# A change to a kernel

A Trainium2 kernel in raw Bass. Each change is traced through the code before it is run; then its result is given, and at the end why.

## The inputs

From the reference program:

~~~python
kernel_name = 'mk_lm_tower_d4_tok_ids512_r4_c3bbda'
~~~

The reference program's inputs, by name, type and shape:

~~~text
x: int32 [64, 128]
L0_tok_emb_table: float32 [44, 128]
L0_attn_w_qkv: float32 [384, 128]
L0_attn_w_out: float32 [128, 128]
L0_attn_b_out: float32 [128]
L0_ffn_w1: float32 [8, 128, 256]
L0_ffn_b1: float32 [8, 256]
L0_ffn_w2: float32 [8, 256, 128]
L0_ffn_b2: float32 [8, 128]
L0_ffn_wg: float32 [128, 8]
L0_ffn_bg: float32 [8]
L1_attn_keys: float32 [8, 512, 128]
L1_attn_values: float32 [8, 512, 128]
L1_attn_Wqk: float32 [128, 128]
L1_attn_Wv: float32 [128, 128]
L1_attn_Wout: float32 [128, 128]
L1_attn_b_out: float32 [128]
L1_attn_rotations: float32 [16, 4, 64]
L1_ffn_W_gate: float32 [128, 16]
L1_ffn_W1: float32 [16, 128, 256]
L1_ffn_W2: float32 [16, 256, 128]
L2_attn_wq: complex64 [8, 16, 16]
L2_attn_wk: complex64 [8, 16, 16]
L2_attn_wv: complex64 [8, 16, 16]
L2_attn_w1: complex64 [128, 128]
L2_attn_w2: complex64 [128, 128]
L2_attn_gn_scale: float32 [128]
L2_attn_gn_bias: float32 [128]
L2_ffn_Wr: float32 [128, 8]
L2_ffn_br: float32 [8]
L2_ffn_W1: float32 [8, 128, 512]
L2_ffn_b1: float32 [8, 512]
L2_ffn_W2: float32 [8, 512, 128]
L2_ffn_b2: float32 [8, 128]
L3_attn_W_qkv: float32 [128, 256]
L3_attn_gn_qkv_scale: float32 [256]
L3_attn_gn_qkv_bias: float32 [256]
L3_attn_rel_emb: float32 [32, 511]
L3_attn_gn_out_scale: float32 [128]
L3_attn_gn_out_bias: float32 [128]
L3_ffn_router_w: float32 [128, 8]
L3_ffn_router_b: float32 [8]
L3_ffn_gate_up_proj: float32 [8, 128, 512]
L3_ffn_gate_up_proj_bias: float32 [8, 512]
L3_ffn_down_proj: float32 [8, 256, 128]
L3_ffn_down_proj_bias: float32 [8, 128]
~~~

## The kernel

This version passes the check below. Parts that the changes do not touch are left out, as marked.

~~~python
from contextlib import ExitStack
import numpy as np
import concourse.bass as bass
from concourse import mybir
ALU = mybir.AluOpType
ACT = mybir.ActivationFunctionType
AX = mybir.AxisListType.X
F32 = mybir.dt.float32
BF16 = mybir.dt.bfloat16
I32 = mybir.dt.int32
U32 = mybir.dt.uint32
P = 128
SEQS = 64
G = 4
GROUPS = SEQS // G
N = G * P
HEADS = 8
# ... lines 18 to 24 left out
    def sb(self, name, shape, dt=F32):
        return self.stack.enter_context(self.nc.sbuf_tensor(f"{self.tag}_{name}", shape, dt))
# ... lines 27 to 35 left out
class Chain:
    def __init__(self, eng, sem, i, per):
        self.eng, self.sem, self.base, self.per, self.k = eng, sem, i * per, per, 0
        self.told, self.gates = [], 0
    def done(self, ins):
        self.k += 1
        ins.then_inc(self.sem, 1)
    def tell(self, ins, sem, value):
        ins.then_inc(sem, 1)
        self.told.append((sem, value))
    def settle(self):
        self.eng.wait_ge(self.sem, self.base + self.k)
        for sem, value in self.told:
            self.eng.wait_ge(sem, value)
        self.told = []
    def gate(self, cells):
        self.settle()
        self.done(self.eng.memset(cells[0:1, self.gates:self.gates + 1], 0.0))
        self.gates += 1
    def close(self):
        assert self.k == self.per, (self.k, self.per)
def bc(ap, shape):
    return ap.to_broadcast(shape)
class Front:
    DVE_STEPS = 9
    def __init__(self, nc, s, stack, tag, bank=0):
# ... lines 62 to 76 left out
        self.own = q.sem("ln_own")
    def dve(self, eng, i):
        v = self.nc.vector
        h = self.s.h
        c = Chain(eng, self.own, i, self.DVE_STEPS)
# ... lines 82 to 87 left out
        c.tell(v.tensor_scalar(self.veps[:, :], self.mv[:, :, 1], LN_EPS, None, ALU.add), self.veps_ready, i + 1)
        eng.wait_ge(self.rstd_ready, i + 1)
        eng.wait_ge(self.turned, i * G)
        for b in range(G):
            c.tell(v.tensor_scalar(self.xn[:, b, :], h[:, bass.ds(i * G + b, 1), :].rearrange("p a d -> p (a d)"),
# ... lines 93 to 95 left out
    def pool(self, eng, i):
        eng.wait_ge(self.veps_ready, i + 1)
        self.nc.gpsimd.tensor_tensor(self.rstd[:, :], self.veps[:, :], self.s.minus_half[:, 0:G],
# ... lines 99 to 114 left out
def build_constants(nc, s, stack):
# ... lines 116 to 118 left out
    s.minus_half = q.sb("minus_half", [P, 64])
    s.ramp_row = q.sb("ramp_row", [P, P])
# ... lines 121 to 126 left out
    with nc.Block() as block:
        @block.gpsimd
        def _(eng):
            nc.gpsimd.memset(s.ident[:, :], 0.0).then_inc(zeroed, 1)
            nc.gpsimd.memset(s.minus_half[:, :], -0.5).then_inc(made, 1)
# ... lines 132 to 138 left out
        def _(eng):
            eng.wait_ge(ramps, 2)
            nc.vector.tensor_copy(s.ramp_row[:, :], ramp_i[:, :]).then_inc(made, 1)
# ... lines 142 to 145 left out
def phase_embed(nc, s, a):
    with ExitStack() as stack:
# ... lines 148 to 155 left out
        after = q.sb("after", [SEQS, P])
# ... lines 157 to 166 left out
        loaded, own, seg_done, seg_stored = q.sem("loaded"), q.sem("own"), q.sem("seg_done"), q.sem("seg_stored")
        wide, hot, table_ready, embedded, copied = (q.sem("wide"), q.sem("hot"), q.sem("table_ready"),
                                                    q.sem("embedded"), q.sem("copied"))
        with nc.Block() as block:
            @block.sync
            def _(eng):
# ... lines 173 to 178 left out
                with eng.Fori(0, s.groups) as i:
                    eng.wait_ge(hot, i * 2)
# ... lines 181 to 185 left out
            def _(eng):
                v = nc.vector
                c = Chain(eng, own, 0, 19)
                eng.wait_ge(loaded, 48)
                c.done(v.tensor_copy(tok[:, :], tok_i[:, :]))
                c.tell(v.tensor_scalar(table[:, :], table[:, :], float(np.sqrt(np.float32(P))), None, ALU.mult), table_ready, 1)
# ... lines 192 to 219 left out
                c.tell(v.tensor_tensor_scan(seg[:, :], ones[:, :], change[:, :], 0.0, ALU.mult, ALU.add), seg_done, 1)
                c.close()
                with eng.Fori(0, s.groups) as i:
                    eng.wait_ge(wide, i * 32 + 32)
                    eng.wait_ge(embedded, i * G)
                    v.tensor_tensor(hot_tok[:, :], tok_wide[:, :], bc(s.ramp_col[:, 0:1], [P, N]),
                                    ALU.is_equal).then_inc(hot, 1)
                    v.tensor_tensor(hot_seg[:, :], seg_wide[:, :], bc(s.ramp_col[:, 0:1], [P, N]),
                                    ALU.is_equal).then_inc(hot, 1)
            @block.tensor
            def _(eng):
                eng.wait_ge(table_ready, 1)
                with eng.Fori(0, s.groups) as i:
                    eng.wait_ge(hot, i * 2 + 2)
# ... lines 234 to 245 left out
def load_moe(nc, s, a, stack, tags):
    s.moe = {}
    with nc.Block() as block:
        todo = []
        for tag in tags:
            spec = MOES[tag]
            q = Pool(nc, stack, tag)
            E, F, HF = spec["experts"], spec["wide"], spec["hidden"]
# ... lines 254 to 257 left out
            m.loaded = nc.alloc_semaphore(tag + "_loaded")
# ... lines 259 to 274 left out
        def _(eng):
            for dst, src, sem in todo:
                eng.dma_start(dst, src).then_inc(sem, 16)
# ... lines 278 to 288 left out
def phase_moe(nc, s, tag):
# ... lines 290 to 294 left out
    UNITS = E * NF
    with ExitStack() as stack:
# ... lines 297 to 313 left out
        biases_done, own = q.sem("biases_done"), q.sem("own")
        if glu:
# ... lines 316 to 319 left out
            sig_ready, gate_ready, prepared = q.sem("sig_ready"), q.sem("gate_ready"), q.sem("prepared")
        steps = {"relu": 19, "gelu": 20, "top1": 12, "glu": 19}[kind]
        with nc.Block() as block:
# ... lines 323 to 328 left out
            def _(eng):
                t = nc.tensor
                eng.wait_ge(m.loaded, 16 * m.loads)
                def first(i, k):
                    if k >= len(LANES):
                        if glu:
                            e, c = divmod(k - len(LANES), NF)
# ... lines 336 to 341 left out
                    e, c = divmod(k, NF)
# ... lines 343 to 386 left out
            def _(eng):
                act = nc.scalar.activation
                if glu:
                    eng.wait_ge(prepared, 2)
# ... lines 391 to 422 left out
            def _(eng):
                v = nc.vector
                eng.wait_ge(m.loaded, 16 * m.loads)
                if glu:
                    v.tensor_scalar(b1_sig[:, :, :], m.b1[:, :, :], 1.702, None, ALU.mult).then_inc(prepared, 1)
                    v.tensor_scalar(b1_up[:, :, :], m.b1[:, :, :], 1.0, None, ALU.add).then_inc(prepared, 1)
                    eng.wait_ge(prepared, 2)
                f.dve(eng, 0)
                with eng.Fori(0, s.groups) as i:
                    c = Chain(eng, own, i, steps)
                    rams = s.ramp_row[:, 0:E].unsqueeze(1)
                    def route():
                        eng.wait_ge(routed, i + 1)
                        scores = s.ps[1][:, 0:G * E].rearrange("p (a e) -> p a e", a=G)
                        if biased:
                            c.done(v.tensor_tensor(logits[:, :, :], scores, bc(m.router_b[:, :].unsqueeze(1), [P, G, E]),
                                                   ALU.add))
                        else:
                            c.done(v.tensor_reduce(peak[:, :], scores, AX, ALU.max))
                            c.settle()
                            c.tell(v.tensor_tensor(shifted[:, :, :], scores, bc(peak[:, :].unsqueeze(2), [P, G, E]),
# ... lines 444 to 449 left out
                            c.done(v.tensor_tensor(logits[:, :, :], shifted[:, :, :],
                                                   bc(total[:, :].unsqueeze(2), [P, G, E]), ALU.mult))
# ... lines 452 to 459 left out
                        if kind in ("relu", "glu"):
                            c.tell(v.tensor_tensor(gates[:, 0, :], top[:, :, 1], top[:, :, 0],
# ... lines 462 to 471 left out
                        if kind == "top1":
                            c.tell(v.tensor_tensor(combine[:, :, :], bc(rams, [P, G, E]),
                                                   bc(index[:, :, 0:1], [P, G, E]), ALU.is_equal), picked, i + 1)
                            c.settle()
                            return
                        for k in range(2):
                            c.done(v.tensor_tensor(pick[:, k, :, :], bc(rams, [P, G, E]),
                                                   bc(index[:, :, k:k + 1], [P, G, E]), ALU.is_equal))
                        c.settle()
                        for k in range(2):
                            c.done(v.tensor_tensor(pick[:, k, :, :], pick[:, k, :, :],
                                                   bc(gates[:, k, :].unsqueeze(2), [P, G, E]), ALU.mult))
                        c.settle()
                        c.tell(v.tensor_tensor(combine[:, :, :], pick[:, 0, :, :], pick[:, 1, :, :],
# ... lines 486 to 549 left out
def phase_nystrom(nc, s, a):
    M = 64
    ITERS = 6
    K = HEADS // 2
    R = G * K
# ... lines 555 to 557 left out
    with ExitStack() as stack:
# ... lines 559 to 563 left out
        two = q.sb("two", [P, M])
# ... lines 565 to 575 left out
        am = q.sb("am", [P, R, M])
# ... lines 577 to 597 left out
        loaded, zeroed, prepared, two_steps = q.sem("loaded"), q.sem("zeroed"), q.sem("prepared"), q.sem("two_steps")
# ... lines 599 to 602 left out
        exp3, exp2, exp1, own, own_early = q.sem("exp3"), q.sem("exp2"), q.sem("exp1"), q.sem("own"), q.sem("own_early")
        am_ready, am_turned, aT_ready, cols_ready, sums_turned = (q.sem("am_ready"), q.sem("am_turned"), q.sem("aT_ready"),
# ... lines 605 to 613 left out
        FAR = [5, 6, 7, 0]
        E1_ORDER = [1, 2, 3, 0]
        with nc.Block() as block:
# ... lines 617 to 630 left out
            def _(eng):
                t = nc.tensor
                eng.wait_ge(prepared, 2)
# ... lines 634 to 646 left out
                with eng.Fori(0, s.groups) as i:
# ... lines 648 to 662 left out
                    eng.wait_ge(am_ready, i * 2 + 2)
                    carry_wait(nc, s, 5)
                    for k in range(R):
                        mm = t.transpose(s.ps[FAR[k // K]][0:M, (k % K) * P:(k % K + 1) * P], am[:, k, :], s.ident[:, :])
# ... lines 667 to 742 left out
            def _(eng):
# ... lines 744 to 753 left out
                with eng.Fori(0, s.groups) as i:
# ... lines 755 to 758 left out
                    for b in range(G):
                        eng.wait_ge(shifted2, i * G + b + 1)
                        act(am[:, b * K:(b + 1) * K, :], am[:, b * K:(b + 1) * K, :], ACT.Exp).then_inc(exp2, 1)
# ... lines 762 to 770 left out
                    for n in range(2 * G):
                        eng.wait_ge(e_turned, i * 2 * G + n + 1)
                        b = E1_ORDER[n] if n < G else n - G
                        dst, bank = (e1T, s.ps[1 + b]) if n < G else (e3T, s.ps[FAR[b]])
                        act(dst[:, b * K:(b + 1) * K, :].rearrange("p k n -> p (k n)"), bank[:, :],
# ... lines 776 to 796 left out
            def _(eng):
                v = nc.vector
                v.memset(ones[:, :], 1.0).then_inc(prepared, 1)
                eng.wait_ge(loaded, 48)
                v.tensor_tensor(two[:, :], s.ident[:, 0:M], s.ident[:, M:2 * M], ALU.add).then_inc(two_steps, 1)
                eng.wait_ge(two_steps, 1)
                v.tensor_scalar(two[:, :], two[:, :], 2.0, None, ALU.mult).then_inc(prepared, 1)
                eng.wait_ge(prepared, 2)
                eng.wait_ge(zeroed, 2)
                eng.wait_ge(mask_steps, 3)
                def landmarks(c, i):
# ... lines 808 to 813 left out
                    c.tell(v.tensor_tensor(mq[:, :, :, :],
                                           bc(sums[:, 0, :].rearrange("p (b m) -> p b m", b=G).unsqueeze(2), [P, G, HEADS, M]),
                                           bc(mask[:, :].unsqueeze(1).unsqueeze(3), [P, G, HEADS, M]), ALU.mult),
# ... lines 817 to 823 left out
                    c.tell(v.tensor_scalar(kx[:, :, P:W], by_seq, 0.5, None, ALU.mult), marks, i * 2 + 2)
# ... lines 825 to 827 left out
                early = Chain(eng, own_early, 0, 3)
                landmarks(early, 0)
                early.close()
                with eng.Fori(0, s.groups) as i:
                    c = Chain(eng, own, i, STEPS)
                    for b in range(G):
# ... lines 834 to 842 left out
                        for y in range(2):
                            three, small, p3, p2 = views[y]
                            three_in = v.tensor_tensor(e3[:, b, 2 * y:2 * y + 2, :], three, bc(p3.unsqueeze(2), [P, 2, P]), ALU.add)
# ... lines 846 to 849 left out
                            small_in = v.tensor_tensor(am[:, b * K + 2 * y:b * K + 2 * y + 2, :], small,
                                                         bc(p2.unsqueeze(2), [P, 2, M]), ALU.add)
# ... lines 852 to 855 left out
                    for b in range(G):
# ... lines 857 to 860 left out
                        v.tensor_tensor(e1[:, b, :, :, :].rearrange("p k h m -> p (k h) m"),
                                        s.ps[1 + b][:, :].rearrange("p (g m) -> p g m", m=M),
                                        bc(peak1[:, b, :].unsqueeze(2), [P, HEADS, M]), ALU.add).then_inc(shifted1, 1)
                    eng.wait_ge(exp2, i * G + G)
                    c.done(v.tensor_reduce(sum2[:, :], am[:, :, :], AX, ALU.add))
# ... lines 866 to 868 left out
                    c.tell(v.tensor_tensor(am[:, :, :], am[:, :, :], bc(sum2[:, :].unsqueeze(2), [P, R, M]), ALU.mult),
                           am_ready, i * 2 + 1)
                    c.settle()
                    v.tensor_reduce(row_sums[:, :], am[:, :, :], AX, ALU.add, apply_absolute_value=True).then_inc(am_ready, 1)
# ... lines 873 to 888 left out
                    c.done(v.tensor_tensor(yt[:, :, 0, :], am[:, :, :], bc(coef[:, :].unsqueeze(2), [P, R, M]), ALU.mult))
                    eng.wait_ge(t0_done, i + 1)
                    for b in range(G):
                        for h, rows in HALVES:
                            product = s.ps[FAR[b]][rows, :].rearrange("p (k c m) -> p k c m", k=K, c=2)[:, :, h, :]
                            ins = v.tensor_tensor(yt[rows, b * K:(b + 1) * K, 1, :], product,
                                                  bc(coef[rows, b * K:(b + 1) * K].unsqueeze(2), [M, K, M]), ALU.mult)
                            if b == G - 1 and h:
                                c.tell(ins, t_copied, i + 1)
                            else:
                                c.done(ins)
                    c.settle()
                    def complement(it, b):
                        for h, rows in HALVES:
                            last = v.scalar_tensor_tensor(um[rows, b * K:(b + 1) * K, h, :], yt[rows, b * K:(b + 1) * K, 1, :],
                                                          -1.0, bc(two[rows, :].unsqueeze(1), [M, K, M]), ALU.mult, ALU.add)
# ... lines 905 to 922 left out
                    for h, rows in HALVES:
                        last = v.tensor_tensor(kv[rows, :, :],
                                               s.ps[5][rows, :].rearrange("p (k c d) -> p k c d", c=2, d=DH)[:, :, h, :],
                                               bc(sum3[rows, :].unsqueeze(2), [M, R, DH]), ALU.mult)
                    last.then_inc(kv_ready, 1)
                    eng.wait_ge(att_done, i + 1)
                    v.tensor_tensor(att[:, :, :], s.ps[7][:, :].rearrange("p (k d) -> p k d", d=DH),
                                    bc(sum1[:, :].unsqueeze(2), [P, G * HEADS, DH]), ALU.mult).then_inc(att_ready, 1)
                    landmarks(c, i + 1)
                    eng.wait_ge(out_done, i + 1)
                    c.done(v.tensor_tensor(res[:, :, :], s.ps[5][:, :].rearrange("p (a d) -> p a d", a=G),
                                           bc(b_out[:, :].unsqueeze(1), [P, G, P]), ALU.add))
# ... lines 935 to 940 left out
CHUNK = 4
HASHES = 4
ENTRIES = HASHES * P
BUCKETS = P // CHUNK
ROT = 64
KEY_TOP = 224 * ENTRIES
def phase_lsh(nc, s, a):
    with ExitStack() as stack:
        q = Pool(nc, stack, "lsh")
        st = q.sb("st", [P, CHUNK, (s.groups + 1) * G * HEADS])
# ... lines 951 to 953 left out
        loaded, zeroed, prepared, keys_stored = q.sem("loaded"), q.sem("zeroed"), q.sem("prepared"), q.sem("keys_stored")
        lsh_keys(nc, s, a, w_raw, wide, keys, loaded, zeroed, prepared, keys_stored)
        lsh_sort(nc, s, st, keys)
        lsh_attend(nc, s, a, st, w_raw, wide)
def lsh_keys(nc, s, a, w_raw, wide, keys, loaded, zeroed, prepared, keys_stored):
    with ExitStack() as stack:
# ... lines 960 to 972 left out
        hot = q.sb("hot", [P, 4, 8, ROT], BF16)
# ... lines 974 to 977 left out
        projected, qkT_ready, rotated, taken, key_ready, key_turned, keyT_ready, own = (
            q.sem("projected"), q.sem("qkT_ready"), q.sem("rotated"), q.sem("taken"), q.sem("key_ready"),
            q.sem("key_turned"), q.sem("keyT_ready"), q.sem("own"))
        BANKS = [[1, 2, 3, 4], [5, 6, 7, 0]]
        with nc.Block() as block:
# ... lines 983 to 1006 left out
            def _(eng):
                t = nc.tensor
                eng.wait_ge(prepared, 3)
# ... lines 1010 to 1058 left out
            def _(eng):
# ... lines 1060 to 1062 left out
                v.tensor_copy(wide[:, :, :, 0:DH], w_raw[:, 0, :].rearrange("p (n r c) -> p n r c", n=2, r=4)).then_inc(prepared, 1)
                eng.wait_ge(ramps, 2)
                v.tensor_copy(weight[:, :], weight_i[:, :]).then_inc(prepared, 1)
                v.tensor_copy(base[:, :], base_i[:, :]).then_inc(prepared, 1)
                eng.wait_ge(prepared, 3)
                f.dve(eng, 0)
                with eng.Fori(0, s.groups) as i:
                    c = Chain(eng, own, i, G * 19)
                    for b in range(G):
# ... lines 1072 to 1088 left out
                        for r in range(4):
                            ins = v.tensor_tensor(hot[:, r, :, :], views[r],
                                                  bc(best[:, 8 * r:8 * r + 8].unsqueeze(2), [P, 8, ROT]), ALU.is_equal)
                            if r < 3:
                                c.done(ins)
                            else:
                                c.tell(ins, taken, i * G + b + 1)
                        c.settle()
                        flat = hot[:, :, :, :].rearrange("p r g i -> p (r g) i")
                        c.done(v.tensor_tensor(flat, flat, bc(weight[:, :].unsqueeze(1), [P, 32, ROT]), ALU.mult))
# ... lines 1099 to 1105 left out
                        c.done(v.scalar_tensor_tensor(kb, by_head(first[:, :]), float(ENTRIES),
                                                      bc(base[:, :].unsqueeze(1), [P, HEADS, HASHES]), ALU.mult, ALU.add))
                        c.settle()
                        c.tell(v.scalar_tensor_tensor(kb, by_head(pos[:, :]), float(ROT * ENTRIES), kb, ALU.mult, ALU.add),
# ... lines 1110 to 1113 left out
def lsh_sort(nc, s, st, keys):
    tiles = s.groups * G * HEADS // P
    with ExitStack() as stack:
# ... lines 1117 to 1122 left out
        own, token_ready, turned, copied = (q.sem("own"), q.sem("token_ready"), q.sem("turned"),
# ... lines 1124 to 1126 left out
        with nc.Block() as block:
# ... lines 1128 to 1134 left out
            def _(eng):
                v = nc.vector
                for n in range(tiles):
                    c = Chain(eng, own, n, per)
# ... lines 1139 to 1143 left out
                        c.done(v.match_replace(key[:, n % 2, :], eight, key[:, n % 2, :], -1.0))
                        c.settle()
                    c.done(v.tensor_scalar(token_i[:, :], ranked[:, :], -1.0, float(KEY_TOP), ALU.mult, ALU.add))
                    c.settle()
                    c.done(v.tensor_scalar(token_i[:, :], token_i[:, :], 2, P - 1, ALU.logical_shift_right, ALU.bitwise_and))
                    c.settle()
                    if n:
                        eng.wait_ge(turned, n)
                    v.tensor_copy(token[:, :], token_i[:, :]).then_inc(token_ready, 1)
                    eng.wait_ge(token_ready, n + 1)
                    c.close()
            @block.tensor
            def _(eng):
                for n in range(tiles):
                    eng.wait_ge(token_ready, n + 1)
                    if n:
                        eng.wait_ge(copied, n)
                    for r in range(CHUNK):
                        mm = nc.tensor.transpose(s.ps[0][:, r * P:(r + 1) * P], token[:, r::CHUNK], s.ident[:, :])
                    mm.then_inc(turned, 1)
            @block.scalar
            def _(eng):
                for n in range(tiles):
                    eng.wait_ge(turned, n + 1)
                    nc.scalar.activation(st[:, :, n * P:(n + 1) * P], s.ps[0][:, :].rearrange("p (r n) -> p r n", r=CHUNK),
                                         ACT.Copy).then_inc(copied, 1)
                eng.wait_ge(copied, tiles)
def lsh_attend(nc, s, a, st, w_raw, wide):
    UNITS = 8
    V = DH + 1
    with ExitStack() as stack:
        q = Pool(nc, stack, "lsa")
        f = Front(nc, s, stack, "lsaf")
        w_out = q.sb("w_out", [P, P])
        b_out = q.sb("b_out", [P, P])
        shift = q.sb("shift", [P, P])
        shift16 = q.sb("shift16", [P, P], BF16)
        qT = q.sb("qT", [P, 2, N])
        kT = q.sb("kT", [P, 2, N])
        square = q.sb("square", [P, G * HEADS, DH])
        norm2 = q.sb("norm2", [P, G * HEADS])
# ... lines 1185 to 1191 stand in the diff
        z = q.sb("z", [P, 2, 4, P])
        peak = q.sb("peak", [P, 2, 4])
        pT = q.sb("pT", [P, 2, 4, P])
        rsum = q.sb("rsum", [P, G * HEADS])
# ... lines 1196 to 1202 stand in the diff
            q.sem("tok_copied"), q.sem("k_ready"), q.sem("k_turned"), q.sem("kT_ready"))
        am_ready, w_done, wm_ready, c_done, absent_ready, masked, d_done = (
            q.sem("am_ready"), q.sem("w_done"), q.sem("wm_ready"), q.sem("c_done"), q.sem("absent_ready"),
            q.sem("masked"), q.sem("d_done"))
        z_ready, peak_ready, exp_done, p_ready, p_turned, pT_ready, pv_done, att_ready = (
            q.sem("z_ready"), q.sem("peak_ready"), q.sem("exp_done"), q.sem("p_ready"), q.sem("p_turned"),
            q.sem("pT_ready"), q.sem("pv_done"), q.sem("att_ready"))
        att_turned, attT_ready, out_done, h_added = (q.sem("att_turned"), q.sem("attT_ready"), q.sem("out_done"),
                                                     q.sem("h_added"))
        def heads(u):
            two, r = divmod(u, 4)
            return [(2 * o + tile, 2 * two + o, tile, 2 * r + tile) for o in range(2) for tile in range(2)]
        with nc.Block() as block:
            @block.sync
            def _(eng):
                eng.dma_start(w_out[:, :], a["L1_attn_Wout"]).then_inc(loaded, 16)
                eng.dma_start(b_out[:, :], a["L1_attn_b_out"].partition_broadcast(P)).then_inc(loaded, 16)
            @block.gpsimd
            def _(eng):
                g = nc.gpsimd
                g.memset(kpad[:, :, :, :, :], 0.0).then_inc(made, 1)
                g.memset(shift[:, :], 0.0).then_inc(made, 1)
                for n, off in enumerate((0, -1, P - 1)):
                    eng.wait_ge(made, n + 2)
                    g.affine_select(out=shift[:, :], in_=shift[:, :], compare_op=ALU.not_equal, fill=1.0, base=off,
                                    pattern=[[1, P]], channel_multiplier=-1).then_inc(made, 1)
                def root(i):
                    eng.wait_ge(norm_in, i + 1)
                    g.tensor_tensor(rnorm[:, :], norm2[:, :], s.minus_half[:, 0:G * HEADS], ALU.pow).then_inc(norm_out, 1)
                f.pool(eng, 0)
# ... lines 1233 to 1242 stand in the diff
                    root(i + 1)
            @block.tensor
            def _(eng):
                t = nc.tensor
                eng.wait_ge(prepared, 3)
                def project(i):
                    eng.wait_ge(f.xT_ready, i + 1)
                    eng.wait_ge(p_ready, i * UNITS)
                    for n in range(2):
                        t.matmul(s.ps[1 + n][:, :], wide[:, n, :, :].rearrange("p r c -> p (r c)"), f.xT[:, :],
                                 start=True, stop=True).then_inc(projected, 1)
                    for b in range(G):
                        mm = t.matmul(s.ps[3 + b // 2][:, (b % 2) * 256:(b % 2 + 1) * 256], f.xT[:, b * P:(b + 1) * P],
                                      w_raw[:, :, :].rearrange("p n c -> p (n c)"), start=True, stop=True)
                        if b % 2:
                            mm.then_inc(projected, 1)
                f.pe(eng, 0)
                project(0)
                with eng.Fori(0, s.groups) as i:
                    eng.wait_ge(h_added, i)
                    eng.wait_ge(k_ready, i * 2 + 2)
                    for tile in range(2):
                        for b in range(G):
                            mm = t.transpose(s.ps[5 + tile][:, b * P:(b + 1) * P],
                                             kpad[:, b, tile, :, :].rearrange("p r c -> p (r c)"), s.ident[:, :])
                        mm.then_inc(k_turned, 1)
                    def window(u):
                        eng.wait_ge(am_ready, i * UNITS + u + 1)
                        if u:
                            eng.wait_ge(wm_ready, i * UNITS + u)
                        t.matmul(s.ps[7][:, :], shift16[:, :], am[:, u % 4, :, :].rearrange("p n t -> p (n t)"),
                                 start=True, stop=True).then_inc(w_done, 1)
                    def dots(u):
                        two, r = divmod(u, 4)
                        if u >= 2:
                            eng.wait_ge(z_ready, i * UNITS + u - 1)
                        if u:
                            carry_wait(nc, s, 1 + u % 2)
                        for o in range(2):
                            for tile in range(2):
                                rows = slice(32 * r, 32 * r + 32)
                                cols = slice((2 * two + o) * P, (2 * two + o + 1) * P)
# ... lines 1285 to 1287 left out
                    def counts(u):
# ... lines 1289 to 1291 left out
                        for n in range(4):
                            mm = t.matmul(s.ps[5 - u % 2][:, n * P:(n + 1) * P], am[:, u % 4, n, :], wm[:, u % 2, n, :],
# ... lines 1294 to 1302 left out
                    def values(u):
# ... lines 1304 to 1306 left out
                        for n, b, tile, k in heads(u):
# ... lines 1308 to 1329 left out
                    for b in range(G):
                        mm = t.transpose(s.ps[7][:, b * P:(b + 1) * P], flat[:, b * P:(b + 1) * P], s.ident[:, :])
                    mm.then_inc(att_turned, 1)
                    eng.wait_ge(attT_ready, i + 1)
                    for b in range(G):
                        mm = t.matmul(s.ps[5][:, b * P:(b + 1) * P], attT[:, b * P:(b + 1) * P], w_out[:, :],
                                      start=True, stop=True)
                    mm.then_inc(out_done, 1)
                f.finish(eng)
            @block.scalar
            def _(eng):
                act = nc.scalar.activation
                def copies(i):
                    for n in range(2):
                        eng.wait_ge(projected, i * 4 + n + 1)
                        act(qT[:, n, :], s.ps[1 + n][:, :], ACT.Copy).then_inc(qT_ready, 1)
                    for n in range(2):
                        eng.wait_ge(projected, i * 4 + 3 + n)
                        both = s.ps[3 + n][:, :].rearrange("p (b w c) -> p b w c", b=2, w=2)
                        act(square[:, 16 * n:16 * n + 16, :].rearrange("p (b k) d -> p b (k d)", b=2), both[:, :, 0, :],
                            ACT.Square).then_inc(squared, 1)
                        act(va[:, 2 * n:2 * n + 2, :, 0:DH].rearrange("p b k d -> p (b k) d"),
                            s.ps[3 + n][:, :].rearrange("p (b w k d) -> p b w k d", b=2, w=2, d=DH)[:, :, 1, :, :]
                            , ACT.Copy).then_inc(tok_copied, 1)
                f.act(eng, 0)
                copies(0)
                with eng.Fori(0, s.groups) as i:
                    for n in range(2):
                        eng.wait_ge(k_turned, i * 2 + n + 1)
                        act(kT[:, n, :], s.ps[5 + n][:, :], ACT.Copy).then_inc(kT_ready, 1)
                    def windows(u):
                        eng.wait_ge(w_done, i * UNITS + u + 1)
                        eng.wait_ge(c_done, i * UNITS + max(u - 1, 0))
                        act(wm[:, u % 2, :, :].rearrange("p n t -> p (n t)"), s.ps[7][:, :], ACT.Copy).then_inc(wm_ready, 1)
                    def absents(u):
                        eng.wait_ge(c_done, i * UNITS + u + 1)
                        eng.wait_ge(z_ready, i * UNITS + max(u - 1, 0))
                        act(absent[:, u % 2, :, :].rearrange("p n t -> p (n t)"), s.ps[5 - u % 2][:, :], ACT.Relu, bias=1.0,
                            scale=-1.0).then_inc(absent_ready, 1)
                    windows(0)
                    absents(0)
# ... lines 1371 to 1382 stand in the diff
                    f.act(eng, i + 1)
                    copies(i + 1)
                    eng.wait_ge(att_turned, i + 1)
                    act(attT[:, :], s.ps[7][:, :], ACT.Copy).then_inc(attT_ready, 1)
            @block.vector
            def _(eng):
                v = nc.vector
                eng.wait_ge(loaded, 32)
# ... lines 1391 to 1415 stand in the diff
                    c.settle()
# ... lines 1417 to 1430 stand in the diff
                        rs = rsum[:, 16 * two:16 * two + 16]
                        c.done(v.reciprocal(rs, o_all[:, :, DH:V].rearrange("p k d -> p (k d)")))
                        c.settle()
                        v.tensor_tensor(att[:, 16 * two:16 * two + 16, :], o_all[:, :, 0:DH], bc(rs.unsqueeze(2), [P, 16, DH]),
                                        ALU.mult).then_inc(att_ready, 1)
                    eng.wait_ge(norm_out, i + 1)
                    c.done(v.tensor_scalar(rnorm[:, :], rnorm[:, :], float(DH) ** -0.5, None, ALU.mult))
                    c.settle()
                    for n in range(2):
                        eng.wait_ge(tok_copied, i * 2 + n + 1)
                        for o in range(2):
                            b = 2 * n + o
                            src = s.ps[3 + n][:, 256 * o:256 * o + P].rearrange("p (k d) -> p k d", d=DH)
                            ins = v.tensor_tensor(kpad[:, b, :, :, 0:DH].rearrange("p t r d -> p (t r) d"), src,
                                                  bc(rnorm[:, b * HEADS:(b + 1) * HEADS].unsqueeze(2), [P, HEADS, DH]), ALU.mult)
                            if o:
# ... lines 1447 to 1453 stand in the diff
                        zu = z[:, u % 2, :, :]
                        v.scalar_tensor_tensor(zu.rearrange("p n t -> p (n t)"),
                                               absent[:, u % 2, :, :].rearrange("p n t -> p (n t)"), -1e30,
# ... lines 1457 to 1471 stand in the diff
                    chunks(c, i + 1, 0)
                    finish(1)
                    norms(c, i + 1)
                    chunks(c, i + 1, 1)
                    eng.wait_ge(out_done, i + 1)
                    c.done(v.tensor_tensor(res[:, :, :], s.ps[5][:, :].rearrange("p (a d) -> p a d", a=G),
                                           bc(b_out[:, :].unsqueeze(1), [P, G, P]), ALU.add))
                    c.settle()
                    hg = s.h[:, bass.ds(i * G, G), :]
                    v.tensor_tensor(hg, res[:, :, :], hg, ALU.add).then_inc(h_added, 1)
                    eng.wait_ge(h_added, i + 1)
                    c.close()
                eng.wait_ge(norm_out, s.groups + 1)
def phase_retention(nc, s, a):
    EPS = 1e-5
    HALF = HEADS // 2
    with ExitStack() as stack:
        q = Pool(nc, stack, "ret")
        f = Front(nc, s, stack, "retf")
        raw = q.sb("raw", [P, 3, DH, 2])
        wide = q.sb("wide", [P, 4, HEADS, 2, DH])
        w_raw = q.sb("w_raw", [P, 2, P, 2])
        w_re = q.sb("w_re", [P, 2, P])
        decay = q.sb("decay", [P, HEADS, P])
        gn_scale = q.sb("gn_scale", [P, P])
        gn_bias = q.sb("gn_bias", [P, P])
        qm = q.sb("qm", [P, 2, HALF, N])
        kT = q.sb("kT", [P, 2, 2, N])
        slot = q.sb("slot", [P, HALF])
        vv = q.sb("vv", [P, G, HEADS, 2, DH])
        sT = q.sb("sT", [P, 2, 2, 2, HALF, P])
        sig = q.sb("sig", [P, N])
        gate = q.sb("gate", [P, N])
        mean = q.sb("mean", [P, G * HEADS])
        var = q.sb("var", [P, G * HEADS])
        rstd = q.sb("rstd", [P, G * HEADS])
        cen = q.sb("cen", [P, G * HEADS, DH])
        sq = q.sb("sq", [P, G * HEADS, DH])
        zT = q.sb("zT", [P, N])
        mask, mask_steps, make_mask = head_blocks(nc, q, "mask")
# ... lines 1512 to 1516 left out
        z_ready, z_turned, zT_ready, out_done, h_added, own = (q.sem("z_ready"), q.sem("z_turned"), q.sem("zT_ready"),
                                                               q.sem("out_done"), q.sem("h_added"), q.sem("own"))
        UNITS = 4 * G
        SCORE_BANKS = [3, 4, 5, 6]
        with nc.Block() as block:
# ... lines 1522 to 1531 left out
            def _(eng):
                make_mask(eng)
                f.pool(eng, 0)
                with eng.Fori(0, s.groups) as i:
                    f.pool(eng, i + 1)
                    eng.wait_ge(var_ready, i + 1)
                    nc.gpsimd.tensor_tensor(rstd[:, :], var[:, :], s.minus_half[:, 0:G * HEADS],
                                            ALU.pow).then_inc(rstd_ready, 1)
            @block.tensor
            def _(eng):
# ... lines 1542 to 1555 left out
                with eng.Fori(0, s.groups) as i:
# ... lines 1557 to 1569 left out
                    def scores(b):
                        cols = slice(b * P, (b + 1) * P)
                        for tile in range(2):
                            for part in range(2):
                                n = 2 * tile + part
                                if b >= 1:
                                    eng.wait_ge(decayed, i * UNITS + 4 * (b - 1) + n + 1)
                                t.matmul(s.ps[SCORE_BANKS[n]][:, :], kT[:, part, tile, cols], qm[:, tile, :, cols],
                                         start=True, stop=True).then_inc(scored, 1)
# ... lines 1579 to 1588 left out
                    scores(0)
                    for b in range(G):
                        if b + 1 < G:
                            scores(b + 1)
# ... lines 1593 to 1638 left out
            def _(eng):
# ... lines 1640 to 1642 left out
                m = mask[:, :].unsqueeze(2)
                made = 0
                for n, which, parts in ((0, 0, ((0, 0, 1.0), (1, 1, 1.0))), (1, 1, ((0, 0, 1.0), (1, 1, -1.0))),
                                        (2, 1, ((0, 1, 1.0), (1, 0, 1.0))), (3, 2, ((0, 0, 1.0), (1, 1, -1.0)))):
                    for to, of, sign in parts:
                        src = raw[:, which, :, of].unsqueeze(1)
                        v.scalar_tensor_tensor(wide[:, n, :, to, :], bc(src, [P, HEADS, DH]), sign,
                                               bc(m, [P, HEADS, DH]), ALU.mult, ALU.mult).then_inc(weights, 1)
# ... lines 1651 to 1654 left out
                with eng.Fori(0, s.groups) as i:
                    c = Chain(eng, own, i, 6)
# ... lines 1657 to 1661 left out
                    for u in range(UNITS):
                        b, r = divmod(u, 4)
                        eng.wait_ge(scored, i * UNITS + u + 1)
                        eng.wait_ge(y_part, i * G + max(b - 1, 0))
                        tile, part = divmod(r, 2)
# ... lines 1667 to 1680 left out
                    c.tell(v.tensor_tensor(cen[:, :, :], y, bc(mean[:, :].unsqueeze(2), shape), ALU.subtract), centered, i + 1)
# ... lines 1682 to 1684 left out
                    c.tell(v.tensor_scalar(var[:, :], var[:, :], 1.0 / DH, EPS, ALU.mult, ALU.add), var_ready, i + 1)
                    eng.wait_ge(rstd_ready, i + 1)
                    c.done(v.tensor_tensor(cen[:, :, :], cen[:, :, :], bc(rstd[:, :].unsqueeze(2), shape), ALU.mult))
                    c.settle()
                    z4 = cen[:, :, :].rearrange("p (b h) e -> p b (h e)", b=G)
                    c.done(v.tensor_tensor(z4, z4, bc(gn_scale[:, :].unsqueeze(1), [P, G, P]), ALU.mult))
                    c.settle()
                    c.done(v.tensor_tensor(z4, z4, bc(gn_bias[:, :].unsqueeze(1), [P, G, P]), ALU.add))
# ... lines 1693 to 1702 left out
def phase_relative(nc, s, a):
    EPS = 1e-4
    T = 5
# ... lines 1706 to 1708 left out
    with ExitStack() as stack:
# ... lines 1710 to 1743 left out
        (loaded, prepared, own0, col_ready, made, zeroed) = (q.sem("loaded"), q.sem("prepared"), q.sem("own0"),
# ... lines 1745 to 1748 left out
        normed, v_turned, vt_ready, own, own_early = (q.sem("normed"), q.sem("v_turned"), q.sem("vt_ready"), q.sem("own"),
                                                        q.sem("own_early"))
# ... lines 1751 to 1763 left out
        with nc.Block() as block:
# ... lines 1765 to 1793 left out
            def _(eng):
# ... lines 1795 to 1809 left out
                def root(i):
                    eng.wait_ge(gvar_ready, i + 1)
                    g.tensor_tensor(grstd[:, 0:T * G], gvar[:, 0:T * G], s.minus_half[:, 0:T * G], ALU.pow).then_inc(grstd_ready, 1)
                f.pool(eng, 0)
                root(0)
                with eng.Fori(0, s.groups) as i:
# ... lines 1816 to 1818 left out
                    g.tensor_tensor(grstd[:, O], gvar[:, O], s.minus_half[:, 0:G], ALU.pow).then_inc(orstd_ready, 1)
            @block.tensor
            def _(eng):
                t = nc.tensor
                eng.wait_ge(prepared, 7)
# ... lines 1824 to 1828 left out
                eng.wait_ge(prepared, 9)
# ... lines 1830 to 1965 left out
            def _(eng):
# ... lines 1967 to 1971 left out
                for src, dst in ((raw, wide), (raw_sb, wide_sb)):
                    slots = dst[:, 0:4, :].rearrange("p n (r c) -> p n r c", r=4)
                    heads = src[:, :, :].rearrange("p (n r) c -> p n r c", n=2)
                    v.tensor_copy(slots[:, 0:2, :, 0:DH], heads[:, :, :, 0:DH]).then_inc(prepared, 1)
                    v.tensor_copy(slots[:, 2:4, :, 0:D8], heads[:, :, :, D8:DH]).then_inc(prepared, 1)
                    v.tensor_copy(dst[:, 4, :].rearrange("p (h c) -> p h c", h=HEADS), src[:, :, DH:2 * DH]).then_inc(prepared, 1)
                v.memset(f.cells[:, 3:4], 0.0).then_inc(prepared, 1)
                eng.wait_ge(col_ready, 1)
                v.tensor_copy(sb_col[:, :, :].rearrange("p n c -> p (n c)"), s.ps[1][:, 0:2 * T]).then_inc(prepared, 1)
                v.tensor_copy(out_sb[:, :], s.ps[1][:, 2 * T:2 * T + 2]).then_inc(prepared, 1)
                eng.wait_ge(prepared, 9)
                def group_stats(c, i, o, came_in, told_in, came_out, told_var, rstd_in, scale):
# ... lines 1984 to 1988 left out
                    c.tell(v.tensor_tensor(mv[:, o, 1], mv[:, o, 1], at(square), ALU.add), told_in, i + 1)
# ... lines 1990 to 1995 left out
                    c.tell(v.tensor_tensor(at(gvar), at(gvar), at(square), ALU.subtract), told_var, i + 1)
# ... lines 1997 to 2001 left out
                def projection_stats(c, i):
# ... lines 2003 to 2010 left out
                    group_stats(c, i, slice(0, T * G), s.ps[0], stat_in, stat_out, gvar_ready, grstd_ready,
                                bc(sb_col[:, :, 0:1], [P, T, G]))
                    c.tell(v.tensor_tensor(gb[:, 0:T * G].rearrange("p (n b) -> p n b", b=G), bc(sb_col[:, :, 1:2], [P, T, G]),
# ... lines 2014 to 2016 left out
                early = Chain(eng, own_early, 0, 2 * T * G + 7)
                projection_stats(early, 0)
                early.close()
                with eng.Fori(0, s.groups) as i:
                    c = Chain(eng, own, i, 2 * T * G + 7 + 1 + 2 * G + 8)
# ... lines 2022 to 2044 left out
                    v.tensor_tensor(att[:, :].rearrange("p (n e) -> p n e", e=DH),
                                    s.ps[3][:, :].rearrange("p (n e) -> p n e", e=DH),
                                    bc(rsum[:, :].unsqueeze(2), [P, PAIRS, DH]), ALU.mult).then_inc(att_ready, 1)
# ... lines 2048 to 2054 left out
                    group_stats(c, i, O, s.ps[4], ostat_in, ostat_out, ovar_ready, orstd_ready,
                                bc(out_sb[:, 0:1].unsqueeze(1), [P, 1, G]))
                    c.done(v.tensor_tensor(gb[:, O], bc(out_sb[:, 1:2], [P, G]), square[:, O], ALU.subtract))
# ... lines 2058 to 2068 left out
def turned_back(v, eng, i, b, p_turned, probT, probT_ready, s, wve_done):
    eng.wait_ge(wve_done, i)
    for k in range(2):
        eng.wait_ge(p_turned, i * 8 + 2 * b + k + 1)
        heads = probT[:, b * HEADS:(b + 1) * HEADS, :].rearrange("p (u r) t -> p r u t", u=2)
        v.tensor_copy(heads[:, 2 * k:2 * k + 2, :, :], s.ps[1 + k][:, :].rearrange("p (r u t) -> p r u t", r=2, u=2)
# ... lines 2075 to 2142 left out
~~~

## The check

Each version is built for the chip and then run in the instruction-level simulator with its race detector on. The run must end, and the outputs must be finite and agree with the reference within bounds. A version can fail by a data race, a semaphore race, a deadlock, NaN or inf, wrong values, a read of memory that it has not written, or a refusal by the build. The simulator fills memory that was never written with NaN and refuses most reads of bytes that still belong to an earlier tile.

## Change 1, to the kernel above

~~~diff
--- before.py
+++ after.py
@@ -1185,7 +1185,9 @@
         rnorm = q.sb("rnorm", [P, G * HEADS])
         kpad = q.sb("kpad", [P, G, 2, 4, 2 * DH])
         va = q.sb("va", [P, G, HEADS, V])
-        places = q.sb("places", [P, CHUNK, G * HEADS])
+        places = q.sb("places", [P, CHUNK, G * HEADS], BF16)
+        ramp16 = q.sb("ramp16", [P, P], BF16)
+        hot = q.sb("hot", [P, CHUNK, 4, P], BF16)
         am = q.sb("am", [P, 4, 4, P], BF16)
         wm = q.sb("wm", [P, 2, 4, P], BF16)
         absent = q.sb("absent", [P, 2, 4, P], BF16)
@@ -1196,7 +1198,7 @@
         att = q.sb("att", [P, G * HEADS, DH])
         attT = q.sb("attT", [P, N])
         res = q.sb("res", [P, G, P])
-        carry = q.sb("carry", [1, 1])
+        carry = q.sb("carry", [1, UNITS])
         loaded, made, prepared, own, own_early = q.sem("loaded"), q.sem("made"), q.sem("prepared"), q.sem("own"), q.sem("own_early")
         projected, qT_ready, squared, norm_in, norm_out, tok_copied, k_ready, k_turned, kT_ready = (
             q.sem("projected"), q.sem("qT_ready"), q.sem("squared"), q.sem("norm_in"), q.sem("norm_out"),
@@ -1233,10 +1235,10 @@
                 root(0)
                 with eng.Fori(0, s.groups) as i:
                     for u in range(UNITS):
-                        if u == 5:
+                        if u == 6:
                             f.pool(eng, i + 1)
                         eng.wait_ge(absent_ready, i * UNITS + u + 1)
-                        g.tensor_tensor(carry[:, :], s.minus_half[0:1, 0:1], s.minus_half[0:1, 0:1], ALU.add)
+                        g.tensor_tensor(carry[:, u:u + 1], s.minus_half[0:1, 0:1], s.minus_half[0:1, 0:1], ALU.add)
                         g.affine_select(out=absent[:, u % 2, :, :], in_=absent[:, u % 2, :, :], compare_op=ALU.not_equal,
                                         fill=5e-26, base=0, pattern=[[0, 4], [-1, P]],
                                         channel_multiplier=1).then_inc(masked, 1)
@@ -1371,12 +1373,11 @@
                     for u in range(UNITS):
                         if u + 1 < UNITS:
                             windows(u + 1)
+                            absents(u + 1)
                         eng.wait_ge(peak_ready, i * UNITS + u + 1)
                         for n in range(4):
                             last = act(z[:, u % 2, n, :], z[:, u % 2, n, :], ACT.Exp, bias=peak[:, u % 2, n:n + 1])
                         last.then_inc(exp_done, 1)
-                        if u + 1 < UNITS:
-                            absents(u + 1)
                         eng.wait_ge(p_turned, i * UNITS + u + 1)
                         eng.wait_ge(pv_done, i * UNITS + max(u - 1, 0))
                         act(pT[:, u % 2, :, :].rearrange("p n t -> p (n t)"), s.ps[0][:, :], ACT.Copy).then_inc(pT_ready, 1)
@@ -1391,25 +1392,25 @@
                 eng.wait_ge(made, 5)
                 v.tensor_copy(shift16[:, :], shift[:, :]).then_inc(prepared, 1)
                 v.memset(va[:, :, :, DH:V], 1.0).then_inc(prepared, 1)
+                v.tensor_copy(ramp16[:, :], s.ramp_row[:, :]).then_inc(prepared, 1)
                 v.memset(st[:, :, s.groups * G * HEADS:], 0.0).then_inc(prepared, 1)
-                eng.wait_ge(prepared, 3)
+                eng.wait_ge(prepared, 4)
                 def fetch(c, i):
                     c.done(v.tensor_copy(places[:, :, :], st[:, :, bass.ds(i * (G * HEADS), G * HEADS)]))
                     c.settle()
                 def chunks(c, i, u):
-                    for r in range(CHUNK):
-                        for n, b, tile, k in heads(u):
-                            place = places[:, r, b * HEADS + k:b * HEADS + k + 1]
-                            dst = am[:, u % 4, n, :]
-                            if r == 0:
-                                c.done(v.tensor_scalar(dst, s.ramp_row[:, :], place, None, ALU.is_equal))
-                            else:
-                                ins = v.scalar_tensor_tensor(dst, s.ramp_row[:, :], place, dst, ALU.is_equal, ALU.add)
-                                if r == CHUNK - 1 and n == 3:
-                                    c.tell(ins, am_ready, i * UNITS + u + 1)
-                                else:
-                                    c.done(ins)
-                        c.settle()
+                    two, r = divmod(u, 4)
+                    for m in range(CHUNK):
+                        four = places[:, m, :].rearrange("p (b k) -> p b k", k=HEADS)[:, 2 * two:2 * two + 2, 2 * r:2 * r + 2]
+                        c.done(v.tensor_tensor(hot[:, m, :, :].rearrange("p (o t) n -> p o t n", o=2),
+                                               bc(ramp16[:, :].unsqueeze(1).unsqueeze(1), [P, 2, 2, P]),
+                                               bc(four.unsqueeze(3), [P, 2, 2, P]), ALU.is_equal))
+                    c.settle()
+                    c.done(v.tensor_tensor(hot[:, 0:2, :, :], hot[:, 0:2, :, :], hot[:, 2:4, :, :], ALU.add))
+                    c.settle()
+                    c.tell(v.tensor_tensor(am[:, u % 4, :, :], hot[:, 0, :, :], hot[:, 1, :, :], ALU.add),
+                           am_ready, i * UNITS + u + 1)
+                    c.settle()
                 def norms(c, i):
                     eng.wait_ge(squared, i * 2 + 2)
                     c.done(v.tensor_reduce(norm2[:, :], square[:, :, :], AX, ALU.add))
@@ -1417,14 +1418,14 @@
                     c.tell(v.tensor_scalar(norm2[:, :], norm2[:, :], 1e-24, None, ALU.max), norm_in, i + 1)
                     c.settle()
                 f.dve(eng, 0)
-                early = Chain(eng, own_early, 0, 2 + 2 * (4 * CHUNK - 1))
+                early = Chain(eng, own_early, 0, 2 + 2 * (CHUNK + 1))
                 fetch(early, 0)
                 chunks(early, 0, 0)
                 chunks(early, 0, 1)
                 norms(early, 0)
                 early.close()
                 with eng.Fori(0, s.groups) as i:
-                    c = Chain(eng, own, i, 5 + (4 * CHUNK - 1) * UNITS + 3)
+                    c = Chain(eng, own, i, 5 + (CHUNK + 1) * UNITS + 3)
                     def finish(two):
                         eng.wait_ge(pv_done, i * UNITS + 4 * two + 4)
                         o_all = s.ps[6][:, 0:2 * HEADS * V].rearrange("p (k d) -> p k d", d=V)
@@ -1447,7 +1448,7 @@
                                 ins.then_inc(k_ready, 1)
                             else:
                                 c.done(ins)
-                    for u in range(UNITS):
+                    def scores(u):
                         eng.wait_ge(masked, i * UNITS + u + 1)
                         eng.wait_ge(d_done, i * UNITS + u + 1)
                         eng.wait_ge(p_turned, i * UNITS + max(u - 1, 0))
@@ -1457,15 +1458,20 @@
                                                s.ps[1 + u % 2][:, :], ALU.mult, ALU.add).then_inc(z_ready, 1)
                         eng.wait_ge(z_ready, i * UNITS + u + 1)
                         c.tell(v.tensor_reduce(peak[:, u % 2, :], zu, AX, ALU.max, negate=True), peak_ready, i * UNITS + u + 1)
+                    scores(0)
+                    for u in range(UNITS):
                         if u + 2 < UNITS:
                             if u >= 1:
                                 eng.wait_ge(c_done, i * UNITS + u)
                             chunks(c, i, u + 2)
+                        if u + 1 < UNITS:
+                            scores(u + 1)
                         if u == 4:
                             finish(0)
                             f.dve(eng, i + 1)
                         c.settle()
                         eng.wait_ge(exp_done, i * UNITS + u + 1)
+                        zu = z[:, u % 2, :, :]
                         v.tensor_tensor(zu, s.ps[5 - u % 2][:, :].rearrange("p (n t) -> p n t", n=4), zu, ALU.mult).then_inc(p_ready, 1)
                         eng.wait_ge(p_ready, i * UNITS + u + 1)
                     fetch(c, i + 1)
~~~

### Trace

1. The hunks, in order.
- `places` becomes BF16. `ramp16` [P,P] and `hot` [P,4,4,P], both BF16, are added.
- `carry` grows to [1, UNITS].
- Pool: `f.pool` moves from u == 5 to u == 6, and the carry add writes column u.
- Scalar: `absents(u + 1)` moves ahead of the exp of unit u. It touches `absent`, banks 4/5, `c_done`, `z_ready` and `absent_ready`.
- Vector setup: `ramp16` is copied and increments `prepared`; the vector wait becomes 4.
- `chunks` is rewritten with four `is_equal` into `hot` and two adds into `am`.
- Chain constants use CHUNK + 1.
- The score block becomes `scores(u)`, issued one unit ahead, and `zu` is rebuilt for the multiply.

2. Space. `hot` adds 4·4·128·2 = 4096 B, `ramp16` 256 B and `carry` 28 B, while `places` shrinks by 256 B: 4124 B net per partition. The full total cannot be formed, but the printed buffers of this phase are a few KiB each at most, so the growth gives no cause for concern.

3. Does `chunks` compare the right heads? `four` views `places[:, m, :]` as (b k) with k = 8 and takes b in 2·two..2·two+1 and k in 2r..2r+1. For u = 0 that is b 0,1 and k 0,1. For u = 5 (two = 1, r = 1) it is b 2,3 and k 2,3. For u = 7 it is b 2,3 and k 6,7. `heads(5)` gives (n,b,k) = (0,2,2), (1,2,3), (2,3,2), (3,3,3), which is the (o t) order. Both inputs broadcast to [P,2,2,P]. Three free dims on a `tensor_tensor` match "three 3-D patterns", and `mq` already has that form.

4. Values. Tokens and the ramp are integers 0 to 127, exact in bf16. Equality gives 0 or 1, and the sums are at most 4. The pair sum adds slots 0:2 and 2:4, then 0 and 1, so all four members are counted once. No reduction into bf16 appears. The result equals the former `am`.

5. Who writes each new name first? `ramp16` is copied from `s.ramp_row`, made in `build_constants`, and read after `eng.wait_ge(prepared, 4)`. `places` is written by `fetch` and settled. `hot` is fully written by the four compares before `c.settle()`. The in-place add settles too. The last add tells `am_ready`, and the closing settle waits for i·8+u+1, so the next `chunks` cannot overwrite `hot` while it is being read. The Trainium skill's Vector page says the DRAIN does not make a same-engine read-after-write safe; a semaphore wait stands between each such pair here.

6. PE still has `eng.wait_ge(prepared, 3)` although four increments now exist. Can it pass too early? All four come from Vector in the order shift16, va, ramp16, st memset. The skill's PSUM page calls the VectorE queue strict FIFO, so value 3 means that shift16 and va are done. PE reads those two; it reads neither `st` nor `ramp16` in the printed lines. The third increment is always the same one, so the wait is not ambiguous.

7. Chain counts. `chunks` makes 4 + 1 = 5 dones plus a tell. Early: fetch 1 + norms 1 + 10 = 12 = 2 + 2·5. Main: units 2 to 7 are six calls and the next group's 0 and 1 are two, so 40, and the other 8 are unchanged. `close()` holds.

8. Reuse of `am`. At u = 0 `chunks(2)` writes slot 2 and at u = 1 `chunks(3)` writes slot 3, last used by the previous group, whose last `p_ready` followed its counts. At u = 2 `chunks(4)` writes slot 0 after `c_done` ≥ 8i+2, so counts(0) and counts(1) are finished. At u = 5 `chunks(7)` writes slot 3 after `c_done` ≥ 8i+5. Ordered.

9. Is `scores(u + 1)` safe on `z` and `peak`? At u = 0, `scores(1)` writes slot 1 after `p_turned` ≥ 8i. At u = 3, `scores(4)` writes slot 0 after `p_turned` ≥ 8i+3, so unit 2 has been transposed, which implies its exp and multiply. At u = 6, `scores(7)` waits for 8i+6, unit 5. Slot u%2 is untouched while exp(u) runs. `zu` for the multiply is rebuilt with u, and the settle covers `peak_ready`.

10. `absents(u + 1)` early. It writes `absent[(u+1)%2]` after `z_ready` ≥ 8i+u, so scores(u−1), the former reader of the slot, is done; that reader itself waited for its mask. Could counts(u+2) overwrite the bank that multiply(u) reads? It needs wm(u+2), and `windows(u+2)` is issued at trip u+1, behind pT(u), which waits for `p_turned` of u and therefore `p_ready`. With unit 0 and unit 2 on bank 5 that closes. absents(u+1) reads the other bank.

11. `carry`. Formerly absents(u+1) followed exp(u), hence mask(u), and so ordered successive carry writes. Now mask(0) and carry(1) have no such semaphore path. Distinct columns remove the overlap, and column u returns only in the next group, behind the z chain.

12. Does the front deadlock? Vector at u = 4 issues chunks(6), scores(5), finish(0), f.dve. scores(5) needs mask(5). Pool at u = 5 now masks without waiting for the front; `f.pool` stands before mask(6). f.dve supplies `veps_ready`, f.pool supplies `rstd_ready`, then scores(6) comes at trip 5. Had the front call stayed at 5, a cycle would exist; at 6 it is open. finish(0) needs `pv_done` 8i+4, whose pT(3) copy precedes Scalar's trip 4.

13. Does PE issue counts(u+1) before the transposes of u? Exp(u) now waits behind `c_done` 8i+u+2, and p_ready(u) behind scores(u+1). PE's calling order is in omitted lines (1308 to 1329). The printed gates allow the lookahead: dots(1) has no z wait, dots(u+1) needs only scores(u−1), wm and the count banks have two slots, and windows(u+1) already ran before exp(u). Counts issued after the transposes would hang at unit 0, but no printed line shows that order.

14. Forecast: the version should pass. The riskiest new access is the early `absents(u + 1)` with `scores(u + 1)`. Its slots are closed by the `z_ready` and `p_turned` waits and its banks by windows behind pT. The leftover risk is a hang from the omitted PE order; no certain fault was found.

Verdict before the run: it passes the check (chance of passing: 84 in 100).

### Result

The version passed the check.

## Why change 1 passed

A near version deadlocked:

~~~text
DeadlockException: Deadlock detected!
simulate(): machine quiescent with 6 timeline(s) still parked — deadlock:
  Core 0: DVE waits for PL, PL waits for DVE.
  The program has branches, so an instruction said to be still to come may never run.
  Core 0: DVE is stuck at I-4504 (EventSemaphore, just before kernel.py:1456): lsa_masked (Sem152) is 5 and must be >= 6. PL I-3724 (TensorScalarAffineSelect, kernel.py:1242) adds 1 on each pass of its loop, and PL is stuck in that loop at I-3758; 7 more instructions would add to it.
[cut]
~~~

From that version to this one:

~~~diff
--- before.py
+++ after.py
@@ -1236,5 +1236,5 @@
                 with eng.Fori(0, s.groups) as i:
                     for u in range(UNITS):
-                        if u == 5:
+                        if u == 6:
                             f.pool(eng, i + 1)
                         eng.wait_ge(absent_ready, i * UNITS + u + 1)
~~~

The easiest place to break is the cycle between Vector and Pool around the next group's front. `scores(u + 1)` now runs one unit ahead. In trip 4, Vector therefore issues `scores(5)`, with its `eng.wait_ge(masked, i * UNITS + u + 1)`, before `f.dve(eng, i + 1)`. In group 0 that wait needs `masked` at 6. `f.pool(eng, i + 1)` starts with a wait on `veps_ready`, which only that later `f.dve` call raises.

With `if u == 6:`, Pool issues masks 0 to 5 first. `masked` reaches 6, `scores(5)` passes, `f.dve` raises `veps_ready`, Pool's front supplies `rstd_ready`, and mask 6 follows in time for `scores(6)` in trip 5.

The near version differs only in `if u == 5:`. Its Pool enters the front after masks 0 to 4. The message shows this: `lsa_masked` "is 5 and must be >= 6", with DVE waiting for PL and PL for DVE. Pool's I-3758 is likely the `veps_ready` wait; the message does not name that semaphore.

The rule comes from the code and the message: each queue runs in program order, so a wait placed ahead of the increment that its partner needs closes a cycle if the partner blocks on that increment before it has issued the increments that the wait needs.

On a chip. No chip run of this version is shown, and a pass in the simulator leaves that open.

The trace in hindsight. The forecast was right. Step 12 decided it: it put `scores(5)` before `f.dve`, required mask 5 ahead of `f.pool`, and foresaw the cycle at u == 5 that the near version's run reports.

The recount agrees: 12 early steps, 40 + 8 in the loop, 4124 B net, `c_done` at 8i+u+2 before exp(u), and `p_turned` at 8i+3 for `scores(4)`.

Step 13 rested on left-out PE lines. The pass settles that counts(u+1) does not wait behind the transposes of u. Step 2 formed no total; the pass settles that the space suffices. Step 6 leaned on queue order for the PE wait of 3, and the race detector raised nothing there.

To carry over. When a software pipeline moves a consumer's wait one unit earlier, check every other call placed at a fixed unit on the partner engine: the increments that the moved wait needs must be issued before the partner blocks on something the consumer raises later.
